# Attention output path: two head groups share one PSUM accumulator, with repacked output transposes and a permuted output-projection load

A Trainium2 kernel in raw Bass, reviewed for correctness before it was run.

## The reference

~~~python
import numpy as np
import jax
import jax.numpy as jnp
def _softmax(x, axis=-1):
    return jax.nn.softmax(x, axis=axis)
def _gelu(x):
    return jax.nn.gelu(x, approximate=True)
def _silu(x):
    return jax.nn.silu(x)
def _sigmoid(x):
    return jax.nn.sigmoid(x)
def _layernorm(x, axis=-1, eps=1e-05):
    m = jnp.mean(x, axis=axis, keepdims=True)
    v = jnp.var(x, axis=axis, keepdims=True)
    return (x - m) / jnp.sqrt(v + eps)
def _scatter_add(tgt, idx, src, axis=0):
    return tgt.at[idx].add(src)
def _segment_sum(src, seg, n):
    return jax.ops.segment_sum(src, seg, n)
kernel_name = 'mk_adaln_d1_jaxref_r8_846b46'
def setup_inputs(seed: int=0):
    np.random.seed(seed)
    _w = jnp.asarray
    def _L0_attn_setup():
        import jax, jax.numpy as jnp
        import numpy as np
        N_FILTERS = 128
        N_HEADS = 16
        key = jax.random.key(seed)
        k1, k2, k3 = jax.random.split(key, 3)
        x = jax.random.normal(k1, (8, 128, N_FILTERS), dtype=jnp.float32)
        w_qkv = jax.random.normal(k2, (N_FILTERS, N_FILTERS * 3), dtype=jnp.float32) * (0.02 / N_FILTERS) ** 0.5
        w_out = jax.random.normal(k3, (N_FILTERS, N_FILTERS), dtype=jnp.float32) * (0.02 / N_FILTERS) ** 0.5
        return {'x': x, 'w_qkv': w_qkv, 'w_out': w_out}
    _L0_attn_in = _L0_attn_setup()
    def _L0_ffn_setup():
        import jax, jax.numpy as jnp
        import numpy as np
        TOP_K = 2
        EPS = 1e-20
        def _moe(x, w_router, w_gate, w_up, w_down):
            B, S, D = x.shape
            E = w_router.shape[1]
            xf = x.reshape(-1, D)
            T = xf.shape[0]
            scores = jax.nn.softmax(xf @ w_router, axis=-1)
            topk_w, topk_idx = jax.lax.top_k(scores, TOP_K)
            topk_w = topk_w / (jnp.sum(topk_w, axis=-1, keepdims=True) + EPS)
            comb = jnp.zeros((T, E), dtype=xf.dtype).at[jnp.arange(T)[:, None], topk_idx].set(topk_w)
            g = jnp.einsum('td,edh->eth', xf, w_gate)
            u = jnp.einsum('td,edh->eth', xf, w_up)
            h = jax.nn.silu(g) * u
            out_e = jnp.einsum('eth,ehd->etd', h, w_down)
            y = jnp.einsum('etd,te->td', out_e, comb)
            return y.reshape(B, S, D)
        key = jax.random.key(seed)
        ks = jax.random.split(key, 5)
        B, S, D, E, H = (2, 256, 128, 8, 176)
        sd = 1.0 / np.sqrt(D)
        sh = 1.0 / np.sqrt(H)
        return {'x': jax.random.normal(ks[0], (B, S, D), dtype=jnp.float32), 'w_router': jax.random.normal(ks[1], (D, E), dtype=jnp.float32) * sd, 'w_gate': jax.random.normal(ks[2], (E, D, H), dtype=jnp.float32) * sd, 'w_up': jax.random.normal(ks[3], (E, D, H), dtype=jnp.float32) * sd, 'w_down': jax.random.normal(ks[4], (E, H, D), dtype=jnp.float32) * sh}
    _L0_ffn_in = _L0_ffn_setup()
    _L0_c = _w((lambda *s: np.random.randn(*s).astype(np.float32) * 0.05)(8, 128))
    _L0_wmod = _w((lambda *s: np.random.randn(*s).astype(np.float32) * 0.05)(128, 6 * 128) * 128 ** (-0.5))
    _d = {'L0_attn_x': _L0_attn_in['x'], 'L0_attn_w_qkv': _L0_attn_in['w_qkv'], 'L0_attn_w_out': _L0_attn_in['w_out'], 'L0_ffn_w_router': _L0_ffn_in['w_router'], 'L0_ffn_w_gate': _L0_ffn_in['w_gate'], 'L0_ffn_w_up': _L0_ffn_in['w_up'], 'L0_ffn_w_down': _L0_ffn_in['w_down'], 'L0_c': _L0_c, 'L0_wmod': _L0_wmod}
    _x0 = _d['L0_attn_x']
    _d['L0_attn_x'] = jax.random.normal(jax.random.fold_in(jax.random.key(seed), 1), (8, 512, 128), dtype=_x0.dtype)
    del _x0
    return _d
def reference(L0_attn_x, L0_attn_w_qkv, L0_attn_w_out, L0_ffn_w_router, L0_ffn_w_gate, L0_ffn_w_up, L0_ffn_w_down, L0_c, L0_wmod):
    def _L0_attn_ref(x, w_qkv, w_out):
        import jax, jax.numpy as jnp
        import numpy as np
        N_FILTERS = 128
        N_HEADS = 16
        b, n, c = x.shape
        h = N_HEADS
        d = c // h
        qkv = jnp.einsum('bnc,ce->bne', x, w_qkv)
        q, k, v = jnp.split(qkv, 3, axis=-1)
        to_heads = lambda t: t.reshape(b, n, h, d).transpose(0, 2, 1, 3)
        q, k, v = (to_heads(q), to_heads(k), to_heads(v))
        scale = jnp.sqrt(jnp.asarray(c, jnp.float32))
        attn = jnp.einsum('bhnd,bhmd->bhnm', q, k) / scale
        attn = jax.nn.softmax(attn, axis=-1)
        out = jnp.einsum('bhnm,bhmd->bhnd', attn, v)
        out = out.transpose(0, 2, 1, 3).reshape(b, n, c)
        return jnp.einsum('bnc,co->bno', out, w_out)
    def _L0_ffn_ref(x, w_router, w_gate, w_up, w_down):
        import jax, jax.numpy as jnp
        import numpy as np
        TOP_K = 2
        EPS = 1e-20
        def _moe(x, w_router, w_gate, w_up, w_down):
            B, S, D = x.shape
            E = w_router.shape[1]
            xf = x.reshape(-1, D)
            T = xf.shape[0]
            scores = jax.nn.softmax(xf @ w_router, axis=-1)
            topk_w, topk_idx = jax.lax.top_k(scores, TOP_K)
            topk_w = topk_w / (jnp.sum(topk_w, axis=-1, keepdims=True) + EPS)
            comb = jnp.zeros((T, E), dtype=xf.dtype).at[jnp.arange(T)[:, None], topk_idx].set(topk_w)
            g = jnp.einsum('td,edh->eth', xf, w_gate)
            u = jnp.einsum('td,edh->eth', xf, w_up)
            h = jax.nn.silu(g) * u
            out_e = jnp.einsum('eth,ehd->etd', h, w_down)
            y = jnp.einsum('etd,te->td', out_e, comb)
            return y.reshape(B, S, D)
        return _moe(x, w_router, w_gate, w_up, w_down)
    x = L0_attn_x
    mod = (_silu(L0_c) @ L0_wmod).reshape(L0_c.shape[0], 6, 1, -1)
    sa, ca, ga, sb, cb, gb = (mod[:, 0], mod[:, 1], mod[:, 2], mod[:, 3], mod[:, 4], mod[:, 5])
    ga = (2 * (ga >= 0) - 1) * jnp.maximum(jnp.abs(ga), 0.25)
    gb = (2 * (gb >= 0) - 1) * jnp.maximum(jnp.abs(gb), 0.25)
    h = _layernorm(x, axis=-1) * (1 + ca) + sa
    x = x + ga * _L0_attn_ref(h, L0_attn_w_qkv, L0_attn_w_out)
    h = _layernorm(x, axis=-1) * (1 + cb) + sb
    x = x + gb * _L0_ffn_ref(h, L0_ffn_w_router, L0_ffn_w_gate, L0_ffn_w_up, L0_ffn_w_down)
    return x
_drawn_inputs = setup_inputs
def setup_inputs(seed=0):
    import zlib
    import numpy as np
    out = dict(_drawn_inputs(seed))
    spreads = {}
    factors = {'L0_attn_w_qkv': 22.25, 'L0_attn_w_out': 22.821}
    for name, (base, spread) in spreads.items():
        noise = np.random.default_rng([zlib.crc32(name.encode()), seed]).standard_normal(out[name].shape)
        drawn = base * np.exp(spread * noise) if base else spread * noise
        out[name] = jnp.asarray(drawn.astype(out[name].dtype))
    for name, factor in factors.items():
        out[name] = (out[name] * factor).astype(out[name].dtype)
    return out
~~~

## The kernel before

This version passed the check below.

Parts that the change does not touch are left out, as marked.

~~~python
from contextlib import ExitStack
import concourse.bass as bass
from concourse import mybir
F32 = mybir.dt.float32
F32R = mybir.dt.float32r
BF16 = mybir.dt.bfloat16
ALU = mybir.AluOpType
ACT = mybir.ActivationFunctionType
AX = mybir.AxisListType
def adaln_block(nc, x, w_qkv, w_out, w_router, w_gate, w_up, w_down, c, wmod, out):
    B, N, C = x.shape
    E, _, HID = w_gate.shape
    H = 16
    DH = C // H
    P = 128
    CH = N // P
    G = 4
    NG = H // G
    SLOTS = NG * CH
    AHEAD = 8
    NEXT_BLOCK = 4
    BACK = 5
    LAG = 3
    HIDDEN = 4
    PAIRS = H // 2
    SCORES = 3
    NJ = wmod.shape[1] // C
    SA, CA, GA, SB, CB, GB = range(NJ)
    KT = E * HID // P
    KQ = 6 * DH
    KM = KQ + 3
    KS = P // 2
    VW = 32
    INV_SCALE = float(C) ** -0.5
    LN_EPS, TOPK_EPS, GATE_MIN = 1e-5, 1e-20, 0.25
    Q_HIGH, Q_MID, Q_LOW = 0, 1, 2
    K_LOW, K_HIGH, K_MID = 0, 1, 2
    STORES = 2 * 3
    LOADS = 2
    TASKS = {
        (0, 0): "xT", (0, 2): "max1", (1, 0): "q", (2, 0): "k", (3, 0): "o0", (3, 2): "o1", (4, 0): "o2", (4, 2): "max2",
        (5, 0): "o3", (5, 1): "attnT", (6, 0): "proj", (8, 1): "max3", (9, 0): "v", (10, 2): "x1T", (11, 1): "router",
        (12, 1): "max0", (15, 0): "combT",
    }
    PROJECT = ("xT", "q", "k", "v")
    NEXT = PROJECT + ("max0",)
    OUTPUT = ("o0", "o1", "o2", "o3", "attnT", "proj", "x1T", "router", "combT")
    BEFORE = NEXT
    def owner(b, name):
        return b + 1 if name in NEXT else b - 1 if name in OUTPUT else b
    def tasks(first, last):
        names = [TASKS[k] for k in sorted(TASKS)]
        names = [n for n in names if not (first and n in OUTPUT)]
        return [n for n in names if not (last and n in NEXT)]
    def misc_use(b, first, last, name):
# ... lines 56 to 59 left out
            base = base + len(tasks(True, False)) + (b - 1) * len(tasks(False, False))
        return base + tasks(first, last).index(name)
    def tail_use(n):
        return len(BEFORE) + len(tasks(True, False)) + (B - 2) * len(tasks(False, False)) \
            + len(tasks(False, True)) + n
    TAIL = OUTPUT
    TAIL_AT = {(0, 1): "o0", (1, 0): "o1", (1, 1): "o2", (2, 0): "o3", (2, 1): "attnT", (3, 0): "proj",
               (6, 1): "x1T", (7, 1): "router", (10, 1): "combT"}
    UNITS = SLOTS * G
    TURN = {"row": G * (1 + AHEAD) + 2, "col": G * 1 + 2}
    def score_bank(kind, u):
        return (u + (SCORES - UNITS % SCORES) * (u >= TURN[kind])) % SCORES
    def score_distance(kind, u):
        return next(d for d in range(1, 2 * SCORES) if score_bank(kind, (u - d) % UNITS) == score_bank(kind, u))
    EXPERT_ROWS = [[(e, max(0, e * HID - P * k), min(P, (e + 1) * HID - P * k))
# ... lines 75 to 80 left out
    with ctx:
        def sb(name, shape, dt=F32):
            return ctx.enter_context(nc.sbuf_tensor(name, shape, dt))
        def sem(name):
            return ctx.enter_context(nc.semaphore(name))
        def dram(name, shape, dt):
            return nc.dram_tensor(name, shape, dt, kind="Internal").ap()
# ... lines 88 to 123 left out
        k_stack = [sb(f"k_stack{i}", [P, PAIRS, N], BF16) for i in range(2)]
        v_aug = [sb(f"v_aug{i}", [P, CH, H, VW]) for i in range(2)]
        negmax = [sb(f"negmax{i}", [P, G, CH]) for i in range(2)]
        negmax_rest = sb("negmax_rest", [P, G, CH])
        negmax_parts = sb("negmax_parts", [P, G, 3, CH], BF16)
        more_rows = sb("more_rows", [KS - KQ, 2, C], BF16)
        negmax_T = sb("negmax_T", [G * 3 * CH, P], BF16)
        probs = [sb(f"probs{i}", [P, G, N]) for i in range(2)]
        oT = [sb(f"oT{i}", [P, NG, N]) for i in range(2)]
        sums_inv = sb("sums_inv", [P, CH, H])
        attn = sb("attn", [P, CH, C])
        attnT = sb("attnT", [C, N])
        wo_ga = sb("wo_ga", [C, C])
        bn2 = sb("bn2", [P, CH, 6])
        mv2 = sb("mv2", [P, CH, 2])
# ... lines 139 to 170 left out
        def bank(name):
            return ctx.enter_context(nc.psum_tensor(name, [P, N], F32))
# ... lines 173 to 203 left out
        def over_batches(eng, body):
# ... lines 205 to 208 left out
            body(B - 1, 1, False, True)
        def group(b, n):
            return NG * b + n
        @block.sync
        def _(sp):
            by_rows = "b (k p) c -> p b k c"
            sp.dma_start(x_all[:, 0:1, :, :], x[0:1].rearrange(by_rows, p=P)).then_inc(s["x0_loaded"], 16)
            sp.dma_start(c_sb[:], c).then_inc(s["c_loaded"], 16)
            sp.dma_start(wmod_sb[:], wmod).then_inc(s["wmod_loaded"], 16)
            sp.dma_start(wqkv_sb[:], w_qkv).then_inc(s["wqkv_loaded"], 16)
            sp.dma_start(x_all[:, 1:B, :, :], x[1:B].rearrange(by_rows, p=P)).then_inc(s["x_loaded"], 16)
            sp.dma_start(wo_sb[:], w_out).then_inc(s["wo_loaded"], 16)
            sp.dma_start(wr_sb[:], w_router).then_inc(s["wr_loaded"], 16)
            def store_parts(b, scr, pairs, mid, split, stored):
                sp.wait_ge(s[mid], b + 1)
                for i, pair in enumerate(pairs):
                    if i == 2:
                        sp.wait_ge(s[split], b + 1)
                    for a in range(2):
                        to = scr[a, 2 * DH * i:2 * DH * (i + 1)].rearrange("(t d) r n -> (d r) t n", d=DH)
                        sp.dma_start(to, pair[64 * a:64 * (a + 1)]).then_inc(s[stored], 16)
            def load_stacks(b, par):
                if isinstance(b, int) and b == 0:
# ... lines 232 to 251 left out
            def keep_combT(b):
                sp.wait_ge(s["combT_ready"], b + 2)
                sp.sem_inc(s["waited"])
                sp.dma_start(combT_scr[bass.ds(b, 1)].rearrange("o e n -> e (o n)"), combT[:]).then_inc(s["combT_kept"], 16)
            sp.wait_ge(s["more_ready"], 2)
            for i, scr in enumerate((q_scr, k_scr)):
                for a in range(2):
                    sp.dma_start(scr[a, KQ:KS].rearrange("m r (i c) -> m (r i) c", c=C),
                                 more_rows[:, i, :].unsqueeze(1).to_broadcast([KS - KQ, PAIRS * N // C, C])).then_inc(s["more_stored"], 16)
            def fetch_h(b):
                if isinstance(b, int) and b == 0:
                    sp.wait_ge(s["attn_ready"], CH * (B - 1))
                else:
                    sp.wait_ge(s["h_split"], b)
                sp.wait_ge(s["h2T_kept"], 16 * (b + 1))
                sp.sem_inc(s["waited"])
                sp.dma_start(h_raw, h2T_scr[bass.ds(b, 1)].rearrange("o c n -> c (o n)")).then_inc(s["h_loaded"], 16)
            def spread_weights(b, k):
                if isinstance(b, int) and b == 0:
                    if k in (0, PAIRS):
                        sp.wait_ge(s["exp_done"], UNITS * (B - 1 if k == 0 else B))
# ... lines 273 to 276 left out
                        sp.wait_ge(s["combT_kept"], 16 * (b + 1))
                    sp.wait_ge(s["weighed_ready"], KT * (b - 1) + k + 1)
                    sp.sem_inc(s["waited"])
                for e, r0, r1 in EXPERT_ROWS[k]:
                    sp.dma_start(spread[k][r0:r1], combT_scr[bass.ds(b, 1), e, :].to_broadcast([r1 - r0, N])).then_inc(s[f"spread{k}_loaded"], 16)
            stack(0, 0)
            def load_weights(i):
                if i:
                    sp.wait_ge(s["w_split"], i)
                if i < 2:
                    sp.dma_start(w_raw[:].rearrange("d (e h) -> d e h", e=E), (w_gate, w_up)[i].rearrange("e d h -> d e h")).then_inc(s["w_loaded"], 16)
                else:
                    sp.dma_start(w_raw[:].rearrange("p (k d) -> p k d", k=KT),
# ... lines 290 to 330 left out
        def _(pool):
            nc.gpsimd.memset(ident[:], 0.0).then_inc(s["ident_zeroed"], 1)
            pool.wait_ge(s["ident_zeroed"], 1)
            nc.gpsimd.affine_select(out=ident[:], in_=ident[:], compare_op=ALU.not_equal, fill=1.0, base=0,
                                    pattern=[[-1, P]], channel_multiplier=1).then_inc(s["ident_ready"], 1)
            nc.gpsimd.memset(more_rows[:, 0, :], 0.0).then_inc(s["more_ready"], 1)
            nc.gpsimd.memset(more_rows[:, 1, :], 1.0).then_inc(s["more_ready"], 1)
            nc.gpsimd.memset(neg_half[:], -0.5).then_inc(s["half_ready"], 1)
            def constants(par):
                nc.gpsimd.memset(v_aug[par][:], 0.0).then_inc(s["v_zeroed"], 1)
                pool.wait_ge(s["v_zeroed"], par + 1)
                nc.gpsimd.memset(v_aug[par][:, :, :, DH], 1.0).then_inc(s["v_const"], 1)
            def ln_factors(n, mv, ve, negmean, rstd, shift, ln):
                pool.wait_ge(s[f"{ln}_mv"], n + 1)
                pool.sem_inc(s["waited"])
                nc.gpsimd.tensor_scalar(ve, mv[:, :, 1], LN_EPS, None, ALU.add)
                nc.gpsimd.tensor_scalar(negmean, mv[:, :, 0], -1.0, None, ALU.mult).then_inc(s[f"{ln}_step"], 1)
                pool.wait_ge(s[f"{ln}_step"], 2 * n + 1)
                nc.gpsimd.tensor_tensor(rstd, ve, neg_half[:, 0:rstd.shape[1]], ALU.pow).then_inc(s[f"{ln}_step"], 1)
                pool.wait_ge(s[f"{ln}_step"], 2 * n + 2)
                nc.gpsimd.tensor_tensor(shift, negmean, rstd, ALU.mult).then_inc(s[f"{ln}_ready"], 1)
            def normalise(b, out_sb, rstd, shift, ln, ready):
                whole = [P, CH, C]
                nc.gpsimd.tensor_tensor(out_sb[:], x_all[:, bass.ds(b, 1), :, :].rearrange("p o k c -> p (o k) c"),
                                        rstd.unsqueeze(2).to_broadcast(whole), ALU.mult).then_inc(s[f"{ln}_scaled"], 1)
                pool.wait_ge(s[f"{ln}_scaled"], b + 1)
                nc.gpsimd.tensor_tensor(out_sb[:], out_sb[:], shift.unsqueeze(2).to_broadcast(whole), ALU.add).then_inc(s[ready], 1)
            def normalise1(b):
                if isinstance(b, int) and b < 2:
# ... lines 360 to 388 left out
                pool.wait_ge(s["max_split"], 4 * k + 2)
                pool.sem_inc(s["waited"])
                nc.gpsimd.tensor_copy(negmax_parts[:, :, 1, :], negmax_rest[:]).then_inc(s["max_split"], 1)
                pool.wait_ge(s["max_split"], 4 * k + 3)
                nc.gpsimd.tensor_tensor(negmax_parts[:, :, 2, :], negmax_rest[:], negmax_parts[:, :, 1, :], ALU.subtract).then_inc(s["max_split"], 1)
            def fold_ga(b):
                if not (isinstance(b, int) and b == 0):
                    pool.wait_ge(s["x1_ready"], b)
                nc.gpsimd.tensor_tensor(wo_ga[:], wo_sb[:], ga_rows[:, bass.ds(b, 1), :].rearrange("p o c -> p (o c)"), ALU.mult).then_inc(s["wo_ga_ready"], 1)
            def score(b):
                pool.wait_ge(s["r_inv_ready"], b + 1)
                nc.gpsimd.tensor_tensor(r_score[:, :, 0:E], r_exp[:], r_inv[:].unsqueeze(2).to_broadcast([P, CH, E]), ALU.mult).then_inc(s["r_score_ready"], 1)
            def denominator(b):
                pool.wait_ge(s["r_sorted_ready"], b + 1)
# ... lines 403 to 408 left out
            def combine(b):
# ... lines 410 to 413 left out
                pool.wait_ge(s["combT_ready"], b + 1)
                nc.gpsimd.tensor_tensor(comb[:], r_picked[:], r_den_inv[:].unsqueeze(2).to_broadcast([P, CH, E]), ALU.mult).then_inc(s["comb_step"], 1)
            def low_q(b):
                low_part(b, q_parts[:, Q_LOW, :], q_rest, q_parts[:, Q_MID, :], "q_mid", "q_split")
# ... lines 418 to 422 left out
            pool.wait_ge(s["ident_ready"], 1)
            nc.gpsimd.tensor_copy(ident16[:], ident[:]).then_inc(s["ident16_ready"], 1)
            constants(0)
            low_q(0)
            low_k(0)
            ln1_factors(1, 1, B)
            constants(1)
            nc.gpsimd.memset(r_score[:, :, E:2 * E], -5.0)
            nc.gpsimd.memset(r_top[:], -5.0).then_inc(s["top_const"], 1)
            split_max(0, 0)
            pool.wait_ge(s["mod_ready"], 3)
            pool.wait_ge(s["wo_loaded"], 16)
            def body(b, par, first, last):
                if not last:
                    normalise1(b + 1)
                split_max(b, 1)
                if last:
                    split_weights(0)
# ... lines 441 to 488 left out
        def _(act):
# ... lines 490 to 493 left out
            def exp(b, t, j):
                u = G * t + j
                act.wait_ge(s["col_ready"], UNITS * b + u + 1)
                if j == 0 and not (isinstance(b, int) and b == 0 and t < 2):
                    act.wait_ge(s["pv_done"], SLOTS * b + t - 1)
                nc.scalar.activation(probs[t % 2][:, j, :], s_col[score_bank("col", u)][:], ACT.Exp, scale=INV_SCALE).then_inc(s["exp_done"], 1)
            def save_o(b, par, n):
                act.wait_ge(s["pv_done"], SLOTS * b + CH * (n + 1))
                nc.scalar.activation(oT[par][:, n, :], o_acc[:], ACT.Copy).then_inc(s["o_saved"], 1)
            def middle_part(b, middle, rest, rest_ready, mid):
                act.wait_ge(s[rest_ready], b + 1)
                nc.scalar.activation(middle, rest[:], ACT.Copy).then_inc(s[mid], 1)
            def store_max(b, n):
                act.wait_ge(s["maxT_ready"], group(b, n) + 1)
                nc.scalar.dma_start(max_scr, negmax_T[:]).then_inc(s["max_stored"], 16)
            def place_max(b, par, n):
                act.wait_ge(s["max_stored"], 16 * (group(b, n) + 1))
                rows = max_scr.rearrange("(r a s k) q -> a s r (k q)", r=2, a=2, s=3)
                for a in range(2):
                    nc.scalar.dma_start(q_stack[par][64 * a + KQ:64 * a + KM, 2 * n:2 * n + 2, :], rows[a]).then_inc(s["max_loaded"], 16)
            def evacuate(use, b, par, name):
# ... lines 515 to 518 left out
                elif name == "q":
                    act.wait_ge(s["misc_full"], use + 1)
                    if not (isinstance(b, int) and b == 0):
                        act.wait_ge(s["q_stored"], 16 * STORES * b)
                    nc.scalar.activation(q_parts[:, Q_HIGH, :], misc_f, ACT.Copy).then_inc(s["q_high"], 1)
                elif name == "k":
                    act.wait_ge(s["misc_full"], use + 1)
                    if not (isinstance(b, int) and b == 0):
                        act.wait_ge(s["k_stored"], 16 * STORES * b)
                    nc.scalar.activation(k_parts[:, K_HIGH, :], k_bank(b), ACT.Copy).then_inc(s["k_high"], 1)
                elif name == "v":
                    act.wait_ge(s["misc_full"], use + 1)
                    nc.scalar.activation(v_aug[par][:, :, :, 0:DH], misc_f.rearrange("p (k h d) -> p k h d", k=CH, h=H),
                                         ACT.Copy).then_inc(s["v_ready"], 1)
                elif name.startswith("max"):
                    act.wait_ge(s["misc_full"], use + 1)
                    k = group(b, int(name[3:]))
                    if not (isinstance(b, int) and b == 0 and name == "max0"):
                        act.wait_ge(s["max_loaded"], 32 * k)
                    nc.scalar.activation(negmax_T[:], misc_16[0:G * 3 * CH, 0:P], ACT.Copy).then_inc(s["maxT_ready"], 1)
                elif name == "attnT":
                    act.wait_ge(s["misc_full"], use + 1)
                    nc.scalar.activation(attnT[:], misc_f, ACT.Copy).then_inc(s["attnT_ready"], 1)
                elif name == "x1T":
                    act.wait_ge(s["misc_full"], use + 1)
# ... lines 544 to 550 left out
                elif name == "combT":
                    act.wait_ge(s["misc_full"], use + 1)
                    if not (isinstance(b, int) and b == 0):
                        act.wait_ge(s["combT_kept"], 16 * b)
                    nc.scalar.activation(combT[:], misc_f[0:E, :], ACT.Copy).then_inc(s["combT_ready"], 1)
            def split_weights(i):
                act.wait_ge(s["w_loaded"], 16 * (i + 1))
                nc.scalar.activation((wg_hi, wu_hi, wd_hi)[i][:].rearrange("p k c -> p (k c)"), w_raw[:], ACT.Copy).then_inc(s["w_high"], 1)
            def block_high(b, par):
                act.wait_ge(s["h_loaded"], 16 * (b + 1))
                nc.scalar.activation(h_hi[par][:], h_raw, ACT.Copy).then_inc(s["h_high"], 1)
            act.sem_inc(s["combT_ready"])
            act.wait_ge(s["mod_ready"], 1)
            act.wait_ge(s["v_const"], 1)
            for name in BEFORE:
                if name == "max0":
# ... lines 567 to 574 left out
            MIDDLE_Q, MIDDLE_K, ROUTER_EXP, FIRST_BLOCK = (2, 0), (3, 0), (12, 0), (14, 1)
            STORE_MAX = {(1, 0): 1, (5, 0): 2, (9, 0): 3, (13, 0): 0}
            PLACE_MAX = {(2, 0): 1, (6, 0): 2, (10, 0): 3, (14, 0): 0}
            SPLIT_WEIGHTS = {(2, 1): 0, (6, 1): 1, (10, 1): 2}
            def body(b, par, first, last):
                for t in range(SLOTS):
                    for half in range(3):
                        at = (t, half)
                        if at == (0, 0) and first:
                            act.wait_ge(s["v_const"], 2)
                        if half == 0 and t % CH == 1:
                            if t > 1:
                                save_o(b, par, t // CH - 1)
                            elif not first:
                                save_o(b - 1, 1 - par, NG - 1)
                        if at == MIDDLE_Q and not last:
                            middle_part(b + 1, q_parts[:, Q_MID, :], q_rest, "q_rest_ready", "q_mid")
                        if at == MIDDLE_K and not last:
                            middle_part(b + 1, k_parts[:, K_MID, :], k_rest, "k_rest_ready", "k_mid")
                        if at == FIRST_BLOCK and last:
                            block_high(0, 0)
                        for table, step in ((STORE_MAX, store_max), (PLACE_MAX, place_max)):
                            n = table.get(at)
                            if n is None or (n == 0 and last):
                                continue
# ... lines 600 to 607 left out
                        if last and at in SPLIT_WEIGHTS:
                            split_weights(SPLIT_WEIGHTS[at])
                        if at == ROUTER_EXP and not first:
                            evacuate(None, b - 1, 1 - par, "router")
                        name = TASKS.get(at)
                        if name in tasks(first, last) and name != "router":
                            of = owner(b, name)
                            evacuate(misc_use(b, first, last, name), of, 1 - par if of is not b else par, name)
            over_batches(act, body)
            load_table(ACT.Silu)
            save_o(B - 1, 1, NG - 1)
            def hid_high(b, par, k, wait_ring):
                i = KT * b + k
                act.wait_ge(s["weighed_ready"], i + 1)
                if wait_ring:
                    act.wait_ge(s["down_done"], i + 1 - ring_distance(k))
                nc.scalar.activation(hid_hi[k % HIDDEN][:], weighed[(par + k) % 2], ACT.Copy).then_inc(s["hid_high"], 1)
            def scale_y(b):
                act.wait_ge(s["down_done"], KT * (b + 1))
                if not (isinstance(b, int) and b == 0):
                    act.wait_ge(s["y_back"], b)
                nc.scalar.activation(yT, y_ps, ACT.Copy, scale=mod[:, GB, bass.ds(b, 1)]).then_inc(s["yT_ready"], 1)
            def block_body(b, par, first, last):
                for k in range(KT):
# ... lines 632 to 656 left out
        def _(dve):
# ... lines 658 to 672 left out
            def row_max(b, par, t, j):
# ... lines 674 to 676 left out
                if qc == 0 and j == 0 and not (isinstance(b, int) and b == 0 and n < 2):
                    dve.wait_ge(s["max_split"], 4 * (group(b, n) - 1))
                nc.vector.tensor_reduce(negmax[n % 2][:, j, qc:qc + 1], s_row[score_bank("row", u)][:], AX.X, ALU.max,
                                        negate=True).then_inc(s["row_max"], 1)
            def evacuate(use, b, par, name):
                if name == "q":
                    dve.wait_ge(s["q_high"], b + 1)
                    if not (isinstance(b, int) and b == 0):
                        dve.wait_ge(s["q_split"], b)
                    nc.vector.tensor_tensor(q_rest[:], misc_f, q_parts[:, Q_HIGH, :], ALU.subtract).then_inc(s["q_rest_ready"], 1)
                elif name == "k":
                    dve.wait_ge(s["k_high"], b + 1)
                    if not (isinstance(b, int) and b == 0):
                        dve.wait_ge(s["k_split"], b)
                    nc.vector.tensor_tensor(k_rest[:], k_bank(b), k_parts[:, K_HIGH, :], ALU.subtract).then_inc(s["k_rest_ready"], 1)
                elif name in ("o0", "o1", "o2", "o3"):
                    k = int(name[1])
                    dve.wait_ge(s["misc_full"], use + 1)
                    o = misc_f.rearrange("p (h w) -> p h w", w=VW)
                    nc.vector.reciprocal(sums_inv[:, k, :], o[:, :, DH]).then_inc(s["sums_ready"], 1)
                    dve.wait_ge(s["sums_ready"], CH * b + k + 1)
                    nc.vector.tensor_tensor(attn[:, k, :].rearrange("p (h d) -> p h d", h=H), o[:, :, 0:DH],
                                            sums_inv[:, k, :].unsqueeze(2).to_broadcast([P, H, DH]), ALU.mult).then_inc(s["attn_ready"], 1)
                elif name == "proj":
                    dve.wait_ge(s["misc_full"], use + 1)
                    row = x_all[:, bass.ds(b, 1), :, :].rearrange("p o k c -> p (o k c)")
                    nc.vector.tensor_tensor(row, misc_f, row, ALU.add).then_inc(s["x1_ready"], 1)
                elif name == "router":
                    logits = misc_f[:, 0:CH * E].rearrange("p (k e) -> p k e", e=E)
                    dve.wait_ge(s["misc_full"], use + 1)
                    nc.vector.tensor_reduce(r_max[:], logits, AX.X, ALU.max).then_inc(s["r_max_ready"], 1)
# ... lines 708 to 720 left out
            def softmax_sum(b):
                dve.wait_ge(s["r_exp_ready"], b + 1)
                nc.vector.tensor_reduce(r_sum[:], r_exp[:], AX.X, ALU.add).then_inc(s["r_sum_ready"], 1)
                dve.wait_ge(s["r_sum_ready"], b + 1)
                nc.vector.reciprocal(r_inv[:], r_sum[:]).then_inc(s["r_inv_ready"], 1)
            def sort(b):
                dve.wait_ge(s["r_score_ready"], b + 1)
# ... lines 728 to 737 left out
            def denominator(b):
                dve.wait_ge(s["r_den_ready"], 2 * (b + 1))
                nc.vector.reciprocal(r_den_inv[:], r_den_eps[:]).then_inc(s["r_den_inv_ready"], 1)
            dve.wait_ge(s["x0_loaded"], 16)
            ln1_stats(0)
# ... lines 743 to 754 left out
            g, twice, size = mod[:, GA::GB - GA, :], mod_tmp[:, 0], mod_tmp[:, 1]
            nc.vector.tensor_scalar(twice, g, 0.0, 2.0, ALU.is_ge, ALU.mult).then_inc(s["mod_step"], 1)
            dve.wait_ge(s["mod_step"], 2)
            nc.vector.scalar_tensor_tensor(out=size, in0=twice, scalar=-1.0, in1=g, op0=ALU.add, op1=ALU.mult).then_inc(s["mod_step"], 1)
            dve.wait_ge(s["mod_step"], 3)
            nc.vector.tensor_scalar(size, size, GATE_MIN, None, ALU.max).then_inc(s["mod_step"], 1)
            dve.wait_ge(s["mod_step"], 4)
            nc.vector.scalar_tensor_tensor(out=g, in0=twice, scalar=-1.0, in1=size, op0=ALU.add, op1=ALU.mult).then_inc(s["mod_ready"], 1)
            dve.wait_ge(s["x_loaded"], 16)
            for name in PROJECT:
# ... lines 765 to 775 left out
            REST = {(1, 2): "q", (2, 2): "k"}
            LN2_STATS = [(6, 1), (7, 0), (7, 1), (8, 0), (8, 1)]
            ROUTE = {(12, 1): softmax_sum, (13, 0): sort, (13, 1): pick, (14, 0): denominator}
# ... lines 779 to 806 left out
            def block_body(b, par, first, last):
                for k in range(KT):
# ... lines 809 to 822 left out
                    dve.wait_ge(s["up_ready"], i + 1)
                    nc.vector.tensor_tensor(gated[at], gate_act[at], u_ps[at], ALU.mult).then_inc(s["gated_ready"], 1)
                    name = TAIL_AT.get((k, 1))
                    if first and k > 0 and name:
# ... lines 827 to 831 left out
                    if not (first and k < 2):
                        dve.wait_ge(s["hid_split"], i - 1)
                    nc.vector.tensor_tensor(weighed[at], gated[at], spread[k], ALU.mult).then_inc(s["weighed_ready"], 1)
                    if k == BACK + 1 and not first:
                        finish(b - 1)
# ... lines 837 to 852 left out
        def _(pe):
            def free(b, name):
# ... lines 855 to 858 left out
                elif name == "k":
                    pe.wait_ge(s["k_rest_ready"], b + 1)
                elif name == "v":
                    pe.wait_ge(s["v_ready"], b + 1)
                elif name.startswith("max"):
                    pe.wait_ge(s["maxT_ready"], group(b, int(name[3:])) + 1)
                elif name in ("o0", "o1", "o2", "o3"):
                    pe.wait_ge(s["attn_ready"], CH * b + int(name[1]) + 1)
                elif name == "attnT":
                    pe.wait_ge(s["attnT_ready"], b + 1)
                elif name == "proj":
                    pe.wait_ge(s["x1_ready"], b + 1)
                elif name == "x1T":
                    pe.wait_ge(s["h2T_ready"], b + 1)
                elif name == "router":
                    pe.wait_ge(s["r_logit_ready"], b + 1)
                elif name == "combT":
                    pe.wait_ge(s["combT_ready"], b + 2)
            def task(b, par, name):
# ... lines 878 to 885 left out
                elif name == "v":
                    for k in range(CH):
                        last = nc.tensor.matmul(misc_f[:, C * k:C * (k + 1)], hT[:, P * k:P * (k + 1)], wqkv_sb[:, 2 * C:3 * C],
                                                start=True, stop=True)
                elif name.startswith("max"):
                    pe.wait_ge(s["max_split"], 4 * (group(b, int(name[3:])) + 1))
                    pe.sem_inc(s["waited"])
                    last = nc.tensor.transpose(misc_16[0:G * 3 * CH, 0:P], negmax_parts[:].rearrange("p g s k -> p (g s k)"), ident16[:])
                elif name in ("o0", "o1", "o2", "o3"):
                    k = int(name[1])
                    if k == 0:
                        pe.wait_ge(s["o_saved"], NG * (b + 1))
                    for n in range(NG):
                        last = nc.tensor.transpose(misc_f[:, P * n:P * (n + 1)], oT[par][:, n, P * k:P * (k + 1)], ident[:])
                elif name == "attnT":
                    for k in range(CH):
                        last = nc.tensor.transpose(misc_f[:, P * k:P * (k + 1)], attn[:, k, :], ident[:])
                elif name == "proj":
                    pe.wait_ge(s["attnT_ready"], b + 1)
                    pe.wait_ge(s["wo_ga_ready"], b + 1)
                    for k in range(CH):
                        last = nc.tensor.matmul(misc_f[:, C * k:C * (k + 1)], attnT[:, P * k:P * (k + 1)], wo_ga[:], start=True, stop=True)
                elif name == "x1T":
                    pe.wait_ge(s["x1n_ready"], b + 1)
# ... lines 910 to 920 left out
            def row_scores(b, par, t, j):
# ... lines 922 to 931 left out
                nc.tensor.matmul(s_row[score_bank("row", u)][:], q_stack[par][at:at + KS, head // 2, P * qc:P * (qc + 1)],
                                 k_stack[par][at:at + KS, head // 2, :], start=True, stop=True).then_inc(s["row_ready"], 1)
            def col_scores(b, par, t, j):
                n, kc = t // CH, t % CH
# ... lines 936 to 938 left out
                if kc == 0 and j == 0:
                    pe.wait_ge(s["max_loaded"], 32 * (group(b, n) + 1))
                if not (isinstance(b, int) and b == 0 and u < SCORES):
                    pe.wait_ge(s["exp_done"], UNITS * b + u + 1 - score_distance("col", u))
                nc.tensor.matmul(s_col[score_bank("col", u)][:], k_stack[par][at:at + KS, head // 2, P * kc:P * (kc + 1)],
                                 q_stack[par][at:at + KS, head // 2, :], start=True, stop=True).then_inc(s["col_ready"], 1)
            def weigh(b, par, t):
                n, kc = t // CH, t % CH
                pe.wait_ge(s["exp_done"], UNITS * b + G * (t + 1))
                if kc == 0 and not (isinstance(b, int) and b == 0 and n == 0):
                    pe.wait_ge(s["o_saved"], group(b, n))
                for j in range(G):
                    last = nc.tensor.matmul(o_acc[VW * j:VW * (j + 1), :], v_aug[par][:, kc, G * n + j, :],
                                            probs[t % 2][:, j, :], start=(kc == 0), stop=(kc == CH - 1))
                last.then_inc(s["pv_done"], 1)
            pe.wait_ge(s["c_silu"], 1)
            pe.wait_ge(s["ident_ready"], 1)
            nc.tensor.transpose(s_col[0][:, 0:B], c_act[:], ident[0:B, 0:B]).then_inc(s["mod_full"], 1)
            pe.wait_ge(s["cT_ready"], 1)
            pe.wait_ge(s["wmod_loaded"], 16)
            for j in range(NJ):
                last = nc.tensor.matmul(s_col[1][:, B * j:B * (j + 1)], wmod_sb[:, C * j:C * (j + 1)], cT[:], start=True, stop=True)
            last.then_inc(s["mod_full"], 1)
            FIRST_ROWS = CH + 2
# ... lines 963 to 987 left out
            def body(b, par, first, last):
                mine = tasks(first, last)
                before = None
                def turn(at):
                    nonlocal before
                    name = TASKS.get(at)
# ... lines 994 to 1023 left out
            def product(out_ps, w_hi, w_lo, k, hi, lo, start, stop):
                nc.tensor.matmul(out_ps, w_hi[:, k, :], hi[:], start=start, stop=False)
                nc.tensor.matmul(out_ps, w_hi[:, k, :], lo[:], start=False, stop=False)
                return nc.tensor.matmul(out_ps, w_lo[:, k, :], hi[:], start=False, stop=stop)
            def down(b, k):
                pe.wait_ge(s["hid_split"], KT * b + k + 1)
                if k == 0:
                    if isinstance(b, int) and b == 0:
                        pe.wait_ge(s["o_saved"], NG * B)
                    else:
                        pe.wait_ge(s["yT_ready"], b)
                product(y_ps, wd_hi, wd_lo, k, hid_hi[k % HIDDEN], hid_lo[k % HIDDEN],
                        start=(k == 0), stop=(k == KT - 1)).then_inc(s["down_done"], 1)
            def back(b):
                pe.wait_ge(s["yT_ready"], b + 1)
                if isinstance(b, int) and b == 0:
                    free(B - 1, "combT")
                else:
# ... lines 1042 to 1054 left out
            def block_body(b, par, first, last):
                for k in range(KT):
# ... lines 1057 to 1060 left out
                    if not (first and k < 2):
                        pe.wait_ge(s["gate_acted"], i - 1)
                    product(g_ps[at], wg_hi, wg_lo, k, h_hi[par], h_lo[par], True, True).then_inc(s["gate_ready"], 1)
                    if first and k == 0:
                        weigh(B - 1, 1, SLOTS - 1)
                    if first:
                        tail_task(TAIL_AT.get((k, 0)))
                    if not (first and k < 2):
                        pe.wait_ge(s["gated_ready"], i - 1)
                    product(u_ps[at], wu_hi, wu_lo, k, h_hi[par], h_lo[par], True, True).then_inc(s["up_ready"], 1)
                    if k >= LAG:
                        down(b, k - LAG)
# ... lines 1073 to 1082 left out
_INS = ['L0_attn_x', 'L0_attn_w_qkv', 'L0_attn_w_out', 'L0_ffn_w_router', 'L0_ffn_w_gate', 'L0_ffn_w_up', 'L0_ffn_w_down', 'L0_c', 'L0_wmod']
def kernel(**inputs):
# ... lines 1085 to 1089 left out
    for name in _INS:
        a = np.ascontiguousarray(inputs[name])
        arrays[f"in_{name}"] = a
        args.append(nc.dram_tensor(f"in_{name}", a.shape, mybir.dt.from_np(a.dtype), kind="ExternalInput").ap())
    out = nc.dram_tensor("out", inputs["L0_attn_x"].shape, F32, kind="ExternalOutput").ap()
# ... lines 1095 to 1097 left out
~~~

## The change

Each head fills only 9 of its 32 accumulator rows (8 values and the softmax sum), so the change puts two head groups into one accumulation. The value block moves to the upper half of its 32-column slot, and a window shifted by 16 columns places one group in rows 0–15 and the other in rows 16–31. PSUM copies per batch fall from four to two, and output transposes from 16 in four tasks to eight in two. The head order this produces is absorbed by loading `w_out` into `wo_sb` in 16 permuted row blocks.

~~~diff
--- before.py
+++ after.py
@@ -30,22 +30,26 @@
     KQ = 6 * DH
     KM = KQ + 3
     KS = P // 2
     VW = 32
+    SHARE = 2
+    ROOM = VW // SHARE
+    NO = NG // SHARE
+    OCH = CH // NO
     INV_SCALE = float(C) ** -0.5
     LN_EPS, TOPK_EPS, GATE_MIN = 1e-5, 1e-20, 0.25
     Q_HIGH, Q_MID, Q_LOW = 0, 1, 2
     K_LOW, K_HIGH, K_MID = 0, 1, 2
     STORES = 2 * 3
     LOADS = 2
     TASKS = {
-        (0, 0): "xT", (0, 2): "max1", (1, 0): "q", (2, 0): "k", (3, 0): "o0", (3, 2): "o1", (4, 0): "o2", (4, 2): "max2",
-        (5, 0): "o3", (5, 1): "attnT", (6, 0): "proj", (8, 1): "max3", (9, 0): "v", (10, 2): "x1T", (11, 1): "router",
+        (0, 0): "xT", (0, 2): "max1", (1, 0): "q", (2, 0): "k", (3, 0): "o0", (4, 0): "o1", (4, 2): "max2",
+        (5, 0): "attnT", (6, 0): "proj", (8, 1): "max3", (9, 0): "v", (10, 2): "x1T", (11, 1): "router",
         (12, 1): "max0", (15, 0): "combT",
     }
     PROJECT = ("xT", "q", "k", "v")
     NEXT = PROJECT + ("max0",)
-    OUTPUT = ("o0", "o1", "o2", "o3", "attnT", "proj", "x1T", "router", "combT")
+    OUTPUT = ("o0", "o1", "attnT", "proj", "x1T", "router", "combT")
     BEFORE = NEXT
     def owner(b, name):
         return b + 1 if name in NEXT else b - 1 if name in OUTPUT else b
     def tasks(first, last):
@@ -62,9 +66,9 @@
     def tail_use(n):
         return len(BEFORE) + len(tasks(True, False)) + (B - 2) * len(tasks(False, False)) \
             + len(tasks(False, True)) + n
     TAIL = OUTPUT
-    TAIL_AT = {(0, 1): "o0", (1, 0): "o1", (1, 1): "o2", (2, 0): "o3", (2, 1): "attnT", (3, 0): "proj",
+    TAIL_AT = {(0, 1): "o0", (1, 0): "o1", (2, 1): "attnT", (3, 0): "proj",
                (6, 1): "x1T", (7, 1): "router", (10, 1): "combT"}
     UNITS = SLOTS * G
     TURN = {"row": G * (1 + AHEAD) + 2, "col": G * 1 + 2}
     def score_bank(kind, u):
@@ -128,9 +132,9 @@
         negmax_parts = sb("negmax_parts", [P, G, 3, CH], BF16)
         more_rows = sb("more_rows", [KS - KQ, 2, C], BF16)
         negmax_T = sb("negmax_T", [G * 3 * CH, P], BF16)
         probs = [sb(f"probs{i}", [P, G, N]) for i in range(2)]
-        oT = [sb(f"oT{i}", [P, NG, N]) for i in range(2)]
+        oT = [sb(f"oT{i}", [P, NO, N]) for i in range(2)]
         sums_inv = sb("sums_inv", [P, CH, H])
         attn = sb("attn", [P, CH, C])
         attnT = sb("attnT", [C, N])
         wo_ga = sb("wo_ga", [C, C])
@@ -216,9 +220,8 @@
             sp.dma_start(c_sb[:], c).then_inc(s["c_loaded"], 16)
             sp.dma_start(wmod_sb[:], wmod).then_inc(s["wmod_loaded"], 16)
             sp.dma_start(wqkv_sb[:], w_qkv).then_inc(s["wqkv_loaded"], 16)
             sp.dma_start(x_all[:, 1:B, :, :], x[1:B].rearrange(by_rows, p=P)).then_inc(s["x_loaded"], 16)
-            sp.dma_start(wo_sb[:], w_out).then_inc(s["wo_loaded"], 16)
             sp.dma_start(wr_sb[:], w_router).then_inc(s["wr_loaded"], 16)
             def store_parts(b, scr, pairs, mid, split, stored):
                 sp.wait_ge(s[mid], b + 1)
                 for i, pair in enumerate(pairs):
@@ -259,9 +262,9 @@
                     sp.dma_start(scr[a, KQ:KS].rearrange("m r (i c) -> m (r i) c", c=C),
                                  more_rows[:, i, :].unsqueeze(1).to_broadcast([KS - KQ, PAIRS * N // C, C])).then_inc(s["more_stored"], 16)
             def fetch_h(b):
                 if isinstance(b, int) and b == 0:
-                    sp.wait_ge(s["attn_ready"], CH * (B - 1))
+                    sp.wait_ge(s["attn_ready"], NO * (B - 1))
                 else:
                     sp.wait_ge(s["h_split"], b)
                 sp.wait_ge(s["h2T_kept"], 16 * (b + 1))
                 sp.sem_inc(s["waited"])
@@ -279,8 +282,14 @@
                     sp.sem_inc(s["waited"])
                 for e, r0, r1 in EXPERT_ROWS[k]:
                     sp.dma_start(spread[k][r0:r1], combT_scr[bass.ds(b, 1), e, :].to_broadcast([r1 - r0, N])).then_inc(s[f"spread{k}_loaded"], 16)
             stack(0, 0)
+            for m in range(NO):
+                for i in range(SHARE):
+                    for j in range(G):
+                        to = DH * (SHARE * (G * m + j) + i)
+                        of = DH * (G * (SHARE * m + i) + j)
+                        sp.dma_start(wo_sb[to:to + DH], w_out[of:of + DH]).then_inc(s["wo_loaded"], 16)
             def load_weights(i):
                 if i:
                     sp.wait_ge(s["w_split"], i)
                 if i < 2:
@@ -338,9 +347,9 @@
             nc.gpsimd.memset(neg_half[:], -0.5).then_inc(s["half_ready"], 1)
             def constants(par):
                 nc.gpsimd.memset(v_aug[par][:], 0.0).then_inc(s["v_zeroed"], 1)
                 pool.wait_ge(s["v_zeroed"], par + 1)
-                nc.gpsimd.memset(v_aug[par][:, :, :, DH], 1.0).then_inc(s["v_const"], 1)
+                nc.gpsimd.memset(v_aug[par][:, :, :, ROOM + DH], 1.0).then_inc(s["v_const"], 1)
             def ln_factors(n, mv, ve, negmean, rstd, shift, ln):
                 pool.wait_ge(s[f"{ln}_mv"], n + 1)
                 pool.sem_inc(s["waited"])
                 nc.gpsimd.tensor_scalar(ve, mv[:, :, 1], LN_EPS, None, ALU.add)
@@ -391,8 +400,9 @@
                 nc.gpsimd.tensor_copy(negmax_parts[:, :, 1, :], negmax_rest[:]).then_inc(s["max_split"], 1)
                 pool.wait_ge(s["max_split"], 4 * k + 3)
                 nc.gpsimd.tensor_tensor(negmax_parts[:, :, 2, :], negmax_rest[:], negmax_parts[:, :, 1, :], ALU.subtract).then_inc(s["max_split"], 1)
             def fold_ga(b):
+                pool.wait_ge(s["wo_loaded"], 16 * H)
                 if not (isinstance(b, int) and b == 0):
                     pool.wait_ge(s["x1_ready"], b)
                 nc.gpsimd.tensor_tensor(wo_ga[:], wo_sb[:], ga_rows[:, bass.ds(b, 1), :].rearrange("p o c -> p (o c)"), ALU.mult).then_inc(s["wo_ga_ready"], 1)
             def score(b):
@@ -430,9 +440,8 @@
             nc.gpsimd.memset(r_score[:, :, E:2 * E], -5.0)
             nc.gpsimd.memset(r_top[:], -5.0).then_inc(s["top_const"], 1)
             split_max(0, 0)
             pool.wait_ge(s["mod_ready"], 3)
-            pool.wait_ge(s["wo_loaded"], 16)
             def body(b, par, first, last):
                 if not last:
                     normalise1(b + 1)
                 split_max(b, 1)
@@ -496,11 +505,11 @@
                 act.wait_ge(s["col_ready"], UNITS * b + u + 1)
                 if j == 0 and not (isinstance(b, int) and b == 0 and t < 2):
                     act.wait_ge(s["pv_done"], SLOTS * b + t - 1)
                 nc.scalar.activation(probs[t % 2][:, j, :], s_col[score_bank("col", u)][:], ACT.Exp, scale=INV_SCALE).then_inc(s["exp_done"], 1)
-            def save_o(b, par, n):
-                act.wait_ge(s["pv_done"], SLOTS * b + CH * (n + 1))
-                nc.scalar.activation(oT[par][:, n, :], o_acc[:], ACT.Copy).then_inc(s["o_saved"], 1)
+            def save_o(b, par, m):
+                act.wait_ge(s["pv_done"], SLOTS * b + SHARE * CH * (m + 1))
+                nc.scalar.activation(oT[par][:, m, :], o_acc[:], ACT.Copy).then_inc(s["o_saved"], 1)
             def middle_part(b, middle, rest, rest_ready, mid):
                 act.wait_ge(s[rest_ready], b + 1)
                 nc.scalar.activation(middle, rest[:], ACT.Copy).then_inc(s[mid], 1)
             def store_max(b, n):
@@ -527,9 +536,9 @@
                         act.wait_ge(s["k_stored"], 16 * STORES * b)
                     nc.scalar.activation(k_parts[:, K_HIGH, :], k_bank(b), ACT.Copy).then_inc(s["k_high"], 1)
                 elif name == "v":
                     act.wait_ge(s["misc_full"], use + 1)
-                    nc.scalar.activation(v_aug[par][:, :, :, 0:DH], misc_f.rearrange("p (k h d) -> p k h d", k=CH, h=H),
+                    nc.scalar.activation(v_aug[par][:, :, :, ROOM:ROOM + DH], misc_f.rearrange("p (k h d) -> p k h d", k=CH, h=H),
                                          ACT.Copy).then_inc(s["v_ready"], 1)
                 elif name.startswith("max"):
                     act.wait_ge(s["misc_full"], use + 1)
                     k = group(b, int(name[3:]))
@@ -581,13 +590,13 @@
                     for half in range(3):
                         at = (t, half)
                         if at == (0, 0) and first:
                             act.wait_ge(s["v_const"], 2)
-                        if half == 0 and t % CH == 1:
+                        if half == 0 and t % (SHARE * CH) == 1:
                             if t > 1:
-                                save_o(b, par, t // CH - 1)
+                                save_o(b, par, t // (SHARE * CH) - 1)
                             elif not first:
-                                save_o(b - 1, 1 - par, NG - 1)
+                                save_o(b - 1, 1 - par, NO - 1)
                         if at == MIDDLE_Q and not last:
                             middle_part(b + 1, q_parts[:, Q_MID, :], q_rest, "q_rest_ready", "q_mid")
                         if at == MIDDLE_K and not last:
                             middle_part(b + 1, k_parts[:, K_MID, :], k_rest, "k_rest_ready", "k_mid")
@@ -614,9 +623,9 @@
                             of = owner(b, name)
                             evacuate(misc_use(b, first, last, name), of, 1 - par if of is not b else par, name)
             over_batches(act, body)
             load_table(ACT.Silu)
-            save_o(B - 1, 1, NG - 1)
+            save_o(B - 1, 1, NO - 1)
             def hid_high(b, par, k, wait_ring):
                 i = KT * b + k
                 act.wait_ge(s["weighed_ready"], i + 1)
                 if wait_ring:
@@ -688,16 +697,17 @@
                     dve.wait_ge(s["k_high"], b + 1)
                     if not (isinstance(b, int) and b == 0):
                         dve.wait_ge(s["k_split"], b)
                     nc.vector.tensor_tensor(k_rest[:], k_bank(b), k_parts[:, K_HIGH, :], ALU.subtract).then_inc(s["k_rest_ready"], 1)
-                elif name in ("o0", "o1", "o2", "o3"):
+                elif name in ("o0", "o1"):
                     k = int(name[1])
                     dve.wait_ge(s["misc_full"], use + 1)
-                    o = misc_f.rearrange("p (h w) -> p h w", w=VW)
-                    nc.vector.reciprocal(sums_inv[:, k, :], o[:, :, DH]).then_inc(s["sums_ready"], 1)
-                    dve.wait_ge(s["sums_ready"], CH * b + k + 1)
-                    nc.vector.tensor_tensor(attn[:, k, :].rearrange("p (h d) -> p h d", h=H), o[:, :, 0:DH],
-                                            sums_inv[:, k, :].unsqueeze(2).to_broadcast([P, H, DH]), ALU.mult).then_inc(s["attn_ready"], 1)
+                    o = misc_f.rearrange("p (h w) -> p h w", w=ROOM)
+                    inverse = sums_inv[:, OCH * k:OCH * (k + 1), :].rearrange("p k h -> p (k h)")
+                    nc.vector.reciprocal(inverse, o[:, :, DH]).then_inc(s["sums_ready"], 1)
+                    dve.wait_ge(s["sums_ready"], NO * b + k + 1)
+                    nc.vector.tensor_tensor(attn[:, OCH * k:OCH * (k + 1), :].rearrange("p k (h d) -> p (k h) d", d=DH), o[:, :, 0:DH],
+                                            inverse.unsqueeze(2).to_broadcast([P, OCH * H, DH]), ALU.mult).then_inc(s["attn_ready"], 1)
                 elif name == "proj":
                     dve.wait_ge(s["misc_full"], use + 1)
                     row = x_all[:, bass.ds(b, 1), :, :].rearrange("p o k c -> p (o k c)")
                     nc.vector.tensor_tensor(row, misc_f, row, ALU.add).then_inc(s["x1_ready"], 1)
@@ -861,10 +871,10 @@
                 elif name == "v":
                     pe.wait_ge(s["v_ready"], b + 1)
                 elif name.startswith("max"):
                     pe.wait_ge(s["maxT_ready"], group(b, int(name[3:])) + 1)
-                elif name in ("o0", "o1", "o2", "o3"):
-                    pe.wait_ge(s["attn_ready"], CH * b + int(name[1]) + 1)
+                elif name in ("o0", "o1"):
+                    pe.wait_ge(s["attn_ready"], NO * b + int(name[1]) + 1)
                 elif name == "attnT":
                     pe.wait_ge(s["attnT_ready"], b + 1)
                 elif name == "proj":
                     pe.wait_ge(s["x1_ready"], b + 1)
@@ -890,14 +900,17 @@
                 elif name.startswith("max"):
                     pe.wait_ge(s["max_split"], 4 * (group(b, int(name[3:])) + 1))
                     pe.sem_inc(s["waited"])
                     last = nc.tensor.transpose(misc_16[0:G * 3 * CH, 0:P], negmax_parts[:].rearrange("p g s k -> p (g s k)"), ident16[:])
-                elif name in ("o0", "o1", "o2", "o3"):
+                elif name in ("o0", "o1"):
                     k = int(name[1])
                     if k == 0:
-                        pe.wait_ge(s["o_saved"], NG * (b + 1))
-                    for n in range(NG):
-                        last = nc.tensor.transpose(misc_f[:, P * n:P * (n + 1)], oT[par][:, n, P * k:P * (k + 1)], ident[:])
+                        pe.wait_ge(s["o_saved"], NO * (b + 1))
+                    for part in range(OCH):
+                        chunk = OCH * k + part
+                        for m in range(NO):
+                            at = P * (NO * part + m)
+                            last = nc.tensor.transpose(misc_f[:, at:at + P], oT[par][:, m, P * chunk:P * (chunk + 1)], ident[:])
                 elif name == "attnT":
                     for k in range(CH):
                         last = nc.tensor.transpose(misc_f[:, P * k:P * (k + 1)], attn[:, k, :], ident[:])
                 elif name == "proj":
@@ -944,13 +957,17 @@
                                  q_stack[par][at:at + KS, head // 2, :], start=True, stop=True).then_inc(s["col_ready"], 1)
             def weigh(b, par, t):
                 n, kc = t // CH, t % CH
                 pe.wait_ge(s["exp_done"], UNITS * b + G * (t + 1))
-                if kc == 0 and not (isinstance(b, int) and b == 0 and n == 0):
-                    pe.wait_ge(s["o_saved"], group(b, n))
+                m, i = n // SHARE, n % SHARE
+                first_of, last_of = i == 0 and kc == 0, i == SHARE - 1 and kc == CH - 1
+                if first_of and not (isinstance(b, int) and b == 0 and m == 0):
+                    pe.wait_ge(s["o_saved"], NO * b + m)
+                values = v_aug[par][:].rearrange("p k h w -> p k (h w)")
                 for j in range(G):
-                    last = nc.tensor.matmul(o_acc[VW * j:VW * (j + 1), :], v_aug[par][:, kc, G * n + j, :],
-                                            probs[t % 2][:, j, :], start=(kc == 0), stop=(kc == CH - 1))
+                    at = VW * (G * n + j) + ROOM * (SHARE - 1 - i)
+                    last = nc.tensor.matmul(o_acc[VW * j:VW * (j + 1), :], values[:, kc, at:at + VW],
+                                            probs[t % 2][:, j, :], start=first_of, stop=last_of)
                 last.then_inc(s["pv_done"], 1)
             pe.wait_ge(s["c_silu"], 1)
             pe.wait_ge(s["ident_ready"], 1)
             nc.tensor.transpose(s_col[0][:, 0:B], c_act[:], ident[0:B, 0:B]).then_inc(s["mod_full"], 1)
@@ -1028,9 +1045,9 @@
             def down(b, k):
                 pe.wait_ge(s["hid_split"], KT * b + k + 1)
                 if k == 0:
                     if isinstance(b, int) and b == 0:
-                        pe.wait_ge(s["o_saved"], NG * B)
+                        pe.wait_ge(s["o_saved"], NO * B)
                     else:
                         pe.wait_ge(s["yT_ready"], b)
                 product(y_ps, wd_hi, wd_lo, k, hid_hi[k % HIDDEN], hid_lo[k % HIDDEN],
                         start=(k == 0), stop=(k == KT - 1)).then_inc(s["down_done"], 1)
~~~

## The check

The check is the build for the chip, then a run in the instruction-level simulator with its race detector on. The run must end, and the outputs must be finite and agree with the reference within bounds. The ways it can end:

A. it passes
B. a data race: two accesses to the same memory (SBUF, PSUM or DRAM) that nothing orders, a PSUM bank conflict among them
C. a semaphore race: a wait that different increments can meet, or an increment or clear that is not ordered with a wait and can change what the wait sees
D. deadlock or hang: instructions wait on each other for ever, whether the build finds the cycle, the simulator stops, or the run times out
E. NaN or inf turns up in an output or on the way
F. wrong values: finite, but they differ from the reference by more than the check allows
G. a read of memory that was never written or still holds another tile's data, or an access out of bounds
H. the build refuses the kernel: no space, an operand or instruction that the hardware rules do not allow, or a check of the builder such as low-precision accumulation
I. the chip stops the program with an error

## The review, before the run

**Window into `v_aug`.** Values now sit at columns 16–23 of a slot and the one at column 24; the rest stays zero from the memset.
- For `i == 0` the window is `32*head+16 .. +48`. It holds values at 0–7, the sum at 8 and zeros after that, including the next head's zero columns 0–15.
- For `i == 1` it is `32*head .. +32`, so values land in rows 16–23 and the sum in row 24.
- The highest head with `i == 0` is 11, so its window ends at 400 of 512. No access leaves the tensor.
- The zeros and ones are ordered by `v_const`, then ACT's `v_ready`, then PE.

**PSUM accumulation.** `start=first_of` is true once per pair of groups for each `j`, and each `j` writes its own 32-partition quadrant. By the Trainium skill's PSUM page, the first matmul's clear covers one bank by the quadrants written, so the four open groups do not disturb each other. The second group adds zeros to the first group's rows. All 32 rows are written before `save_o` reads them.

**`pv_done` and `o_saved`.**
- `save_o` runs at t=9 and waits for 16b+8. At the next batch's t=1 it waits for 16(b+1). Both thresholds stood at the same slots before.
- `o_saved` rises by 2 per batch. `weigh` waits for 2b at t=0 and 2b+1 at t=8; the `o0` task waits for 2(b+1); `down` waits for 16. All match.
- No wait is needed at t=4 or t=12, because accumulation simply continues there.

**Transposes and layout.** The `misc_f` column is 128(2·part+m)+32j+16i+d, so in units of 16 the index is 16·part+8m+2j+i. That agrees with `"p (h w) -> p h w", w=ROOM` and the `(k h)` merge of `attn` (strides 128 and 8, 16 heads, mergeable). The `wo_sb` target row is 8(2(4m+j)+i) and its source row is 8(4(2m+i)+j), which is the same permutation. `ga` scales columns only, so it is unaffected.

**`attn` before `attnT`.** `attnT` moved to (5,0), and its predecessor is now `max2`, so its own `free` wait covers only `maxT_ready`. PE has already waited for `attn_ready >= 2b+2` in freeing `o1` before `max2`, and PE runs in order. In the tail, `o1` directly precedes `attnT`. Both are safe.

**Misc bank.** `misc_use` and `tail_use` derive from `TASKS` and `OUTPUT`, which shrink together. `TAIL_AT` keeps `OUTPUT` order. An ACT task at (5,0) after a max at (4,2) repeats the existing (0,2) to (1,0) pattern, so no new cycle appears.

**`sums_ready`, `attn_ready`.** Each gets two increments per batch, and the waits use `NO * b + k + 1`. `fetch_h` waits for 14, reached when batch 6's `o1` is evacuated.

**`wo_loaded`.** Sixteen DMAs of 16 make 256, and `fold_ga` waits for `16 * H`, the full total, so no partial count can pass. The loads follow `stack(0, 0)` on SP. That call needs Pool's `low_q(0)` and `low_k(0)`, which precede any `fold_ga`, so there is no deadlock. Eight-partition slices are legal for DMA.

**`oT` reuse.** Parity alternates by batch. Batch b's reads finish in body b+1 at t=4, before ACT rewrites that buffer in body b+2 at t=9.

**Numerics.** Adding exact zeros leaves the sums unchanged. The reciprocal reads column 8 of every 16, which is always a softmax sum.

**Least trusted place.** `oT` shrinks from four to two `[P, N]` slices. The `fetch_h` wait suggests `h_raw` is a view of `oT[0]`, defined in lines not shown. A view there of slice 2 or 3 would fail at build. One slice is enough for `h_raw`, and the eight slices of `probs` could hold the feed-forward temporaries, so this is a residual risk rather than a finding. An unshown wait still counting `o_saved` or `attn_ready` by four would be the other risk.

Chances: A 82%, B 4%, C 1%, D 4%, E 0.5%, F 3%, G 1%, H 4%, I 0.5%.

Forecast: A.

## The result

The version passed the check. It also gave the right result on a Trainium2 chip.

## Which parts matter

Each of these was run through the same check:

- the change without its part at lines 263 to 395 (from `sp.wait_ge(s["attn_ready"], CH * (B - 1))`) of the kernel before: read memory that it had not written, or went out of bounds ("RuntimeError: Attempt to read data for sbuf tensor wo_sb (id: 8) accessed memory that's uninitialized")
- the change without its part at lines 585 to 699 (from `if half == 0 and t % CH == 1:`) of the kernel before: was refused by the build ("IndexError: index 2 for dimension 1 is out of range [0, 2) for [128, 2, 512]. Note bass does not support negative indexing. /   line 625, in _: over_batches(act, body) /   line 209, in over_batches: body(0, 0, True, False)")
- the change without its part at lines 865 to 1032 (from `elif name in ("o0", "o1", "o2", "o3"):`) of the kernel before: was refused by the build ("IndexError: index 2 for dimension 1 is out of range [0, 2) for [128, 2, 512]. Note bass does not support negative indexing. /   line 211, in over_batches: body(2 * i + 1, 1, False, False) /   line 1025, in body: turn((t, half))")

## Why

With `CH = 4`, `NG = 4` and `SHARE = 2`, the new constants are `ROOM = 16`, `NO = 2` and `OCH = 2`. The change passes because the accumulator layout, the head order and the semaphore thresholds all moved together.

**Shared accumulator.** `at = VW * (G * n + j) + ROOM * (SHARE - 1 - i)` puts the even group's values in rows 0–7 with its sum in row 8. The odd group gets rows 16–23 and 24. All other columns in each window hold the zeros of `constants`, so each group adds exact zeros to the other's rows. The last shifted window, head 11's, ends at column 400 of 512.

The flag `start=first_of` is true at slots 0 and 8 only. The Trainium skill's page "PSUM — Partial Sum Buffer" says that the first matmul of a group clears written-bits over the bank and the quadrants it writes, then overwrites its output. Each `j` has its own quadrant, so the four accumulations stay apart.

Had `start=(kc == 0)` and `stop=(kc == CH - 1)` stayed, slot 4 would have overwritten rows 0–15 with zeros, and the later reciprocal would have met zero sums (not run). With `ROOM * i` in place of the shift, head 15's window would have run to column 528 of 512 (not run).

**Head order.** Within a chunk, a head lands at position `2 * (4m + j) + i`, and the permuted `wo_sb` rows use the same formula. Head 5 has n = 1, j = 1, so m = 0 and i = 1. Its position is 3, and `w_out` rows 40–47 go to `wo_sb` rows 24–31. Keeping the old load order would have given finite wrong values (not run).

**Projection weights.** The sixteen loads each add 16, and `pool.wait_ge(s["wo_loaded"], 16 * H)` waits for all 256. The skill's page "DMA: Bandwidth & Descriptors" says an intermediate count does not tell which bytes have landed, so a wait for 16 would not have ordered `fold_ga` after any given load (not run). The run without the part at lines 263 to 395 stopped on uninitialised `wo_sb`: the old load is gone and these loads replace it.

**Evacuation counts.** `save_o` waits for `SLOTS * b + SHARE * CH * (m + 1)`, which is 16b+8 and 16b+16. `o_saved` rises by 2 per batch. The waits for 2b, 2b+1 and 2(b+1), and for 16 in `down`, all match. The run without the part at lines 585 to 699 kept `t % CH == 1`. In its first body, slots 5 and 9 pass indices 0 and 1, and slot 13 asks for index 2 of a two-slice `oT`, so the build refused it. The run without the part at lines 865 to 1032 was refused with the same index; the old transposes looped over `range(NG)`.

**Attention counts.** `attn_ready` now rises by 2 per batch, 16 in all. `fetch_h` waits for `NO * (B - 1)`, which is 14. The old threshold of 28 could never have been met (not run).

**Not settled.** All three reduced versions fail early, at a missing load or an index. None of them isolates the column window, the start flag, the row permutation or the `fetch_h` count. Those rest on the arithmetic above and on the full version's correct output. Parts of the bodies of `turn` and `misc_use`, and the definition of `h_raw`, are in lines left out. The pass shows that they agree with the change, but not by which lines.

## On a chip

A simulator pass leaves open whether a chip's real timing and its physical PSUM written-bits behave as modelled. Here the chip run also gave the right result, and the PSUM page's measured rule of bank by quadrant supports the four side-by-side accumulations. The result does not show how many chip runs were made, so rare timing effects remain open.

## The review in hindsight

The forecast was right. The deciding steps were the numeric traces: the window per group, the once-per-pair `start=first_of`, and the match between the `misc_f` column index and the `wo_sb` target rows. The review also recounted the thresholds that had changed base, `o_saved`, `sums_ready`, `attn_ready` and `wo_loaded`, against their increments.

Two safe findings were argued more loosely than the rest. For `oT` reuse it wrote that "Batch b's reads finish in body b+1 at t=4, before ACT rewrites that buffer in body b+2 at t=9". That names slots, not an ordering. The ordering is `save_o`'s wait on `pv_done` from matmuls that PE issues after those transposes. For the task order it said that a repeated pattern means "no new cycle appears", which is an analogy and not a trace. Both conclusions fit the pass.

The place it trusted least, the smaller `oT`, was a fair choice. The two refused builds show that an index beyond its two slices is caught at once, as the review said such a view would be.

## What to carry to other kernels

When a change merges several accumulations into one, check that the start flag fires once per merged group, that each part's unused rows receive true zeros, and that every reader uses the new layout. When the number of evacuations or tasks per trip changes, recompute every wait that multiplies the old number, and every index into a buffer that shrank. When one load becomes many on one semaphore, wait for the full total, since a partial DMA count does not say which bytes have landed.
